# A change to a kernel

A Trainium2 kernel in raw Bass. Each change is traced through the code before it is run; then its result is given, and at the end why.

## The inputs

From the reference program:

~~~python
kernel_name = 'mk_seq_postln_d2_jaxref_r8_f1b02a'
~~~

The reference program's inputs, by name, type and shape:

~~~text
L0_attn_x: float32 [4, 1024, 128]
L0_attn_mask: int32 [4, 256]
L0_attn_Wq: float32 [128, 128]
L0_attn_bq: float32 [128]
L0_attn_Wk: float32 [128, 128]
L0_attn_bk: float32 [128]
L0_attn_Wv: float32 [128, 128]
L0_attn_bv: float32 [128]
L0_attn_Wo: float32 [128, 128]
L0_attn_bo: float32 [128]
L0_ffn_Wq: float32 [128, 2560]
L0_ffn_Wkv: float32 [128, 5120]
L0_ffn_Ws: float32 [128, 40]
L0_ffn_Wd: float32 [128, 40]
L0_ffn_Wo: float32 [64, 640]
L1_attn_Wq: float32 [128, 128]
L1_attn_bq: float32 [128]
L1_attn_Wk: float32 [128, 128]
L1_attn_bk: float32 [128]
L1_attn_Wv: float32 [128, 128]
L1_attn_bv: float32 [128]
L1_attn_Wo: float32 [128, 128]
L1_attn_bo: float32 [128]
L1_ffn_w_r: float32 [128, 1]
L1_ffn_b_r: float32 [1]
L1_ffn_W1: float32 [128, 512]
L1_ffn_b1: float32 [512]
L1_ffn_W2: float32 [512, 128]
L1_ffn_b2: float32 [128]
~~~

## The kernel

This version passes the check below. Parts that the changes do not touch are left out, as marked.

~~~python
import concourse.bass as bass
from concourse import mybir
from contextlib import ExitStack, nullcontext
F32 = mybir.dt.float32
F32R = mybir.dt.float32r
BF16 = mybir.dt.bfloat16
I32 = mybir.dt.int32
ALU = mybir.AluOpType
ACT = mybir.ActivationFunctionType
AX = mybir.AxisListType
P = 128
B, T, D = 4, 1024, 128
NT = T // P
HALF = 512
LN_EPS = 1e-5
H = 16
HD = D // H
ONE = 1
class Steps:
    def __init__(self, eng, sem, base=0):
        self.eng, self.sem, self.base, self.n = eng, sem, base, 0
    def done(self, ins):
        ins.then_inc(self.sem, 1)
        self.n += 1
        return ins
# ... lines 26 to 95 left out
def linear_attention(nc, x_dram, out, ps, ident, I):
    ctx = ExitStack()
    with ctx:
        sb = lambda name, shape, dt=F32: ctx.enter_context(nc.sbuf_tensor(name, shape, dt))
        sems, sem = semaphores(nc, ctx, "a_")
        wq, wk, wv, wo = (sb(f"a_{n}", [P, D]) for n in ("wq", "wk", "wv", "wo"))
# ... lines 102 to 109 left out
        xs, xT = sb("a_xs", [P, NT, D]), sb("a_xT", [P, T])
        low, relu, expo = (sb(f"a_{n}", [P, 2, T]) for n in ("low", "relu", "expo"))
        q, k = sb("a_q", [P, T]), sb("a_k", [P, T])
        kv, scan, qscan = sb("a_kv", [P, T]), sb("a_scan", [P, 2, T]), sb("a_qscan", [P, 2, T])
        rden, vals = sb("a_rden", [P, T]), sb("a_vals", [P, T])
        xb, y = sb("a_xb", [P, NT, D]), sb("a_y", [P, NT, D])
        stats, mv, rs, tmp = sb("a_stats", [P, NT, 6]), sb("a_mv", [P, NT, 2]), sb("a_rs", [P, NT]), sb("a_tmp", [P, 2, NT])
        x_in, w_in, ones_rdy, reps, bias_ps, bias_sb = map(sem, ("x_in", "w_in", "ones", "reps", "bias_ps", "bias_sb"))
        xT_ps, xT_sb, qk_ps, low_rdy, exp_rdy, q_rdy = map(sem, ("xT_ps", "xT_sb", "qk_ps", "low", "exp", "q"))
        v_ps, kv_rdy, scan_rdy, qs_rdy, acc_ps = map(sem, ("v_ps", "kv", "scan", "qs", "acc_ps"))
        den_read, vals_rdy, o_ps, xb_rdy, y_rdy, steps = map(sem, ("den_read", "vals", "o_ps", "xb", "y", "steps"))
# ... lines 121 to 175 left out
        def _(pe):
            pe.wait_ge(w_in, W_IN)
            def turn_x(b):
# ... lines 179 to 181 left out
                last.then_inc(xT_ps, 1)
            def batch(b, more):
                pe.wait_ge(xT_sb, b + 1)
# ... lines 185 to 210 left out
                pe.wait_ge(vals_rdy, b + 1)
# ... lines 212 to 220 left out
            nc.tensor.matmul(ps[:, 1, 0:D], ones[0:1, 0:P], rows[:, 1, :], start=True, stop=True).then_inc(bias_ps, 1)
# ... lines 222 to 226 left out
        def _(dve):
# ... lines 228 to 231 left out
            nc.vector.tensor_copy(bo_all[:, :], ps[:, 1, 0:D]).then_inc(bias_sb, 1)
# ... lines 233 to 239 left out
            def batch(b, first):
                norm = iter(()) if first else norm_parts(b - 1)
                st = Steps(dve, steps, b * V_STEPS)
                for j, (src, bias) in enumerate(((q_ps, bq), (k_ps, bk))):
                    dve.wait_ge(qk_ps, 2 * b + j + 1)
                    nc.vector.tensor_scalar(low[:, j, :], src, bias[:, 0:1], 0.0, ALU.add, ALU.min).then_inc(low_rdy, 1)
                    st.done(nc.vector.tensor_scalar(relu[:, j, :], src, bias[:, 0:1], 0.0, ALU.add, ALU.max))
                st.settle()
                for j, dst in enumerate((q, k)):
                    dve.wait_ge(exp_rdy, 2 * b + j + 1)
                    nc.vector.tensor_tensor(dst[:, :], relu[:, j, :], expo[:, j, :], ALU.add).then_inc(q_rdy, 1)
                dve.wait_ge(q_rdy, 2 * b + 2)
                for j in range(NJ):
                    if j >= 1:
                        dve.wait_ge(v_ps, b * HD + j)
                        nc.vector.scalar_tensor_tensor(kv[:, :], vb_ps[(j - 1) % 2], bv_col[:, j - 1:j], k[:, :], ALU.add, ALU.mult).then_inc(kv_rdy, 1)
# ... lines 256 to 258 left out
                    nc.vector.tensor_tensor_scan(scan[:, j % 2, :], ones[:, :], (k if j == 0 else kv)[:, :], 0.0, ALU.mult, ALU.add).then_inc(scan_rdy, 1)
# ... lines 260 to 273 left out
                nc.vector.tensor_tensor(vals[:, :], num_ps, rden[:, :], ALU.mult).then_inc(vals_rdy, 1)
                dve.wait_ge(o_ps, b + 1)
                dve.wait_ge(xb_rdy, b + 1)
                nc.vector.tensor_tensor(y[:, :, :].rearrange("p t c -> p (t c)"), o2_ps, xb[:, :, :].rearrange("p t c -> p (t c)"), ALU.add).then_inc(y_rdy, 1)
                assert st.n == V_STEPS, st.n
            batch(0, True)
            with dve.Fori(1, B) as b:
                batch(b, False)
            for _ in norm_parts(B - 1):
                pass
# ... lines 284 to 290 stand in the diff
    ctx = ExitStack()
# ... lines 292 to 310 stand in the diff
        probs = sb("probs", [P, 4, T])
        psum = sb("psum", [P, 2, T])
        acc, sums = sb("acc", [P, HALF]), sb("sums", [P, 2 * P])
        o = sb("o", [P, NT, DH])
        share, z = sb("share", [P, NT, E, DH]), sb("z", [P, NT, E, DH])
        zT = sb("zT", [P, 2, 3, P])
        y = xT[:, :].rearrange("p (t c) -> p t c", t=NT)
        stats, mv, rs, tmp = sb("stats", [P, NT, 6]), sb("mv", [P, NT, 2]), sb("rs", [P, NT]), sb("tmp", [P, 2, NT])
        recips, good, total = sb("recips", [P, B * NH * NT]), sb("good", [P, 1]), sb("total", [1, 1])
        ok = share[:, :, :, :].rearrange("p t e d -> p (t e d)")[:, 0:B * NH * NT]
        judged = sem("judged")
        if with_max:
            mx, neg_max = sb("mx", [P, NT]), sb("neg_max", [1, T])
            max_ps, max_rdy, neg_ps, neg_rdy = map(sem, ("max_ps", "max", "neg_ps", "neg"))
# ... lines 325 to 332 stand in the diff
        share_rdy, zT_ps, zT_sb, y_rdy, steps = map(sem, ("share_rdy", "zT_ps", "zT_sb", "y_rdy", "steps"))
        z_rdy = [sem("z_rdy0"), sem("z_rdy1")]
        norm_steps = sem("norm_steps")
        proj_b = [ps[:, 0, :], ps[:, 1, :]]
        turn_b, acc_b = ps[:, 2, :], ps[:, 3, :]
        score_b = [ps[:, i:i + 2, :].rearrange("p a n -> p (a n)") for i in (4, 6)]
# ... lines 339 to 353 stand in the diff
                    period(b * NH + h, b, h, h % 2,
                           share=(b - 1, NH - 1) if h == 0 else (b, h - 1),
                           ahead=(h + 2) % NH,
                           start=first and h == 0,
                           has_next=not (last and h == NH - 1),
                           projecting=not (last and h >= NH - 2),
                           project_out=h == 1 and not first,
                           splitting=not (last and h + 3 >= NH),
                           norm_last=h in (2, 3) and not first,
                           gates_next=h in (3, 4, 5) and not last,
                           new_x=h == NH - 2 and not last)
            batches(eng, batch)
        ctx.callback(clear_semaphores, nc, sems)
        block = ctx.enter_context(nc.Block())
# ... lines 368 to 395 stand in the diff
            with only_if(pool, redo):
                pool.sem_inc(psum_rdy, PSUM0)
                pool.sem_inc(share_rdy, SHARE0)
                nc.gpsimd.memset(ones[:, :], 1.0).then_inc(clear, 1)
                nc.gpsimd.memset(beats[:, :, :, :], 0.0).then_inc(clear, 1)
                def low_weights(n, par):
                    pool.wait_ge(w_high, n + 1)
                    nc.gpsimd.tensor_tensor(w[:, par, 1, :, :], raw_w[:, par, :, :], w[:, par, 0, :, :].bitcast(F32), ALU.subtract).then_inc(w_low, 1)
                def add_probs(n, par, i):
# ... lines 405 to 411 left out
                    nc.gpsimd.tensor_tensor(psum[:, par, :], prev, probs[:, i % 4, :], ALU.add).then_inc(psum_rdy, 1)
                def gated_share(n, b, h):
# ... lines 414 to 416 left out
                    nc.gpsimd.tensor_tensor(share[:, :, :, :], o[:, :, :].unsqueeze(2).broadcast_to([P, NT, E, DH]),
                                            picked_of(b, h).unsqueeze(3).broadcast_to([P, NT, E, DH]), ALU.mult).then_inc(share_rdy, 1)
# ... lines 419 to 427 left out
                def residual(b):
                    pool.wait_ge(zT_sb, Z_COPIES * (b + 1))
                    nc.gpsimd.tensor_tensor(y, y, x[:, bass.ds(b * NT, NT), :], ALU.add).then_inc(y_rdy, 1)
# ... lines 431 to 433 left out
                gated_share(B * NH - 1, B - 1, NH - 1)
                residual(B - 1)
        @block.scalar
        def _(act):
            with only_if(act, redo):
                nc.scalar.preload_act_table(ACT.Exp)
                act.sem_inc(exp_rdy, EXP0)
# ... lines 441 to 447 stand in the diff
                def turned_x(b, r):
                    act.wait_ge(xT_ps, 2 * b + r + 1)
                    if r == 0 and not (isinstance(b, int) and b == 0):
                        act.wait_ge(x_low, 2 * b)
                        act.wait_ge(norm_steps, ONE + NORM_STEPS * (b - 1))
                    lo, hi = HALVES[r]
# ... lines 454 to 460 stand in the diff
                        act.wait_ge(proj_ps, U * NH * b)
                    for lo, hi in HALVES:
                        nc.scalar.copy(xh[:, lo:hi], xT[:, lo:hi]).then_inc(x_high, 1)
                def high_part(n, par, r):
# ... lines 465 to 473 stand in the diff
                    nc.scalar.copy(acc[:, :], acc_b).then_inc(acc_sb, 1)
                def copy_sums(n):
                    act.wait_ge(sum_ps, SUM0 + n + 1)
                    act.wait_ge(sumT_ps, SUMT0 + n)
                    nc.scalar.copy(sums[:, :], turn_b[:, 0:2 * P]).then_inc(sum_sb, 1)
                def copy_z(b, t):
                    act.wait_ge(zT_ps, ZT0 + (NT + 1) * b + t + 1)
                    if t < NT:
                        nc.scalar.copy(zT[:, t % 2, 0:2, :], turn_b[:, 0:2 * P].rearrange("p (k c) -> p k c", k=2)).then_inc(zT_sb, 1)
                        nc.scalar.copy(zT[0:DH, t % 2, 2, :], turn_b[0:DH, 2 * P:3 * P]).then_inc(zT_sb, 1)
                    if t == 1:
                        act.wait_ge(norm_steps, ONE + NORM_STEPS * b)
                        act.wait_ge(x_low, 2 * (b + 1) if isinstance(b, int) and b == B - 1 else 2 * (b + 2))
                    if t:
                        nc.scalar.copy(y[:, t - 1, :], turn_b[:, 3 * P:4 * P]).then_inc(zT_sb, 1)
                def period(n, b, h, par, share, ahead, start, has_next, projecting, splitting, project_out, norm_last, gates_next, new_x):
                    for i in range(NT):
# ... lines 491 to 494 left out
                        if 3 <= i < 7 and has_next:
                            high_part(n + 1, 1 - par, i - 3)
                        act.wait_ge(score_ps, NT * n + i + 1)
# ... lines 498 to 503 stand in the diff
                            copy_values(n + 1, 1 - par)
                        if i == 4 and splitting:
# ... lines 506 to 513 left out
                    high_weights(n, n)
                for work in (turned_x, gate_exps):
                    for r in range(2):
# ... lines 517 to 522 stand in the diff
                run_periods(act, period)
                copy_acc(B * NH - 1)
                copy_sums(B * NH - 1)
# ... lines 526 to 528 left out
        def _(pe):
            with only_if(pe, redo):
                pe.sem_inc(pv_done, PV0)
                pe.sem_inc(sum_ps, SUM0)
                pe.sem_inc(sumT_ps, SUMT0)
                pe.sem_inc(accT_ps, ACCT0)
# ... lines 535 to 575 stand in the diff
                        pe.wait_ge(low_rdy, 4 * n + 4)
                        if with_max:
                            query_max(n, par)
# ... lines 579 to 602 left out
                def products(n, par, i):
                    pe.wait_ge(exp_rdy, EXP0 + NT * n + i + 1)
                    if i == 0:
                        pe.wait_ge(acc_sb, ACC0 + n)
                        pe.wait_ge(vals_rdy, VALS0 + n + 1)
# ... lines 608 to 626 left out
                def project_out_piece(b, t):
                    if t == 0:
                        for half in range(2):
                            pe.wait_ge(z_rdy[half], Z0 + NH * (b + 1))
# ... lines 631 to 643 left out
                def period(n, b, h, par, share, ahead, start, has_next, projecting, splitting, project_out, norm_last, gates_next, new_x):
                    for i in range(NT):
# ... lines 646 to 666 left out
                        if project_out or gates_next and h == 3 and i >= 4:
# ... lines 668 to 671 left out
                            if 3 <= i < 7:
                                pe.wait_ge(low_rdy, 4 * (n + 1) + i - 2)
                            if project_out:
# ... lines 675 to 682 stand in the diff
                pe.wait_ge(w_in, 16 * (2 + E))
                pe.wait_ge(clear, 2)
# ... lines 685 to 687 left out
                for n in range(2):
                    for t in range(NT):
                        project(n, n, t, x_of=0)
# ... lines 691 to 693 left out
                last_n = B * NH - 1
# ... lines 695 to 698 left out
                pe.wait_ge(o_rdy, O0 + B * NH)
# ... lines 700 to 706 left out
        def _(dve):
            with only_if(dve, redo):
                dve.sem_inc(mult, MULT0)
                dve.sem_inc(tok_rdy, TOK0)
# ... lines 711 to 714 left out
                def split_x(b):
                    for r, (lo, hi) in enumerate(HALVES):
                        dve.wait_ge(x_high, 2 * b + r + 1)
                        nc.vector.tensor_tensor(xl[:, lo:hi], xT[:, lo:hi], xh[:, lo:hi].bitcast(F32), ALU.subtract).then_inc(x_low, 1)
# ... lines 719 to 725 stand in the diff
                        st.done(nc.vector.reciprocal(gb[:, t:t + 2, :], gb[:, t:t + 2, :]))
                        yield
                    st.settle()
                    g = gb.rearrange("p t (g e) -> p (t g) e", e=E)
                    for e in range(E):
                        for lo, hi, op in ((0, e, ALU.is_ge), (e + 1, E, ALU.is_gt)):
                            if lo < hi:
                                st.done(nc.vector.tensor_tensor(beats[:, :, e, lo:hi], g[:, :, lo:hi], g[:, :, e:e + 1].broadcast_to([P, NT * NG, hi - lo]), op))
                        yield
                    st.settle()
                    for c in range(0, NT * NG, NT * NG // 4):
                        some = slice(c, c + NT * NG // 4)
                        st.done(nc.vector.reduce_sum(mask[:, some, :], beats[:, some, :, :], AX.X))
                        yield
# ... lines 740 to 766 stand in the diff
                    if r < 2:
                        nc.vector.tensor_tensor(kk[DH:P, par, lo:hi], turn_b[DH:P, :], kk[DH:P, par, lo:hi].bitcast(F32), ALU.subtract).then_inc(low_rdy, 1)
                    else:
                        nc.vector.tensor_tensor(ql[:, par, lo:hi], turn_b, qh[:, par, lo:hi].bitcast(F32), ALU.subtract).then_inc(low_rdy, 1)
                def reciprocals(n):
                    dve.wait_ge(sumT_ps, SUMT0 + n + 1)
                    nc.vector.reciprocal(recips[:, bass.ds(n * NT, NT)].rearrange("p (j m) -> p j m", j=4), turn_b[:, 0:2 * P].rearrange("p (m j c) -> p j m c", m=2, j=4)[:, :, :, 0]).then_inc(recip_rdy, 1)
                def normalize(n):
# ... lines 775 to 777 left out
                    nc.vector.tensor_tensor(o[:, :, :].rearrange("p (f j) d -> p f j d", f=2), turn_b.rearrange("p (j f d) -> p f j d", j=4, f=2),
                                            recips[:, bass.ds(n * NT, NT)].rearrange("p (f j) -> p f j", f=2).unsqueeze(3).broadcast_to([P, 2, 4, DH]), ALU.mult).then_inc(o_rdy, 1)
                def add_share(half, n, b, first_head):
# ... lines 781 to 786 left out
                    else:
                        nc.vector.tensor_tensor(zf, zf, sf, ALU.add).then_inc(z_rdy[half], 1)
# ... lines 789 to 794 left out
                def max_rows(n):
                    for qt in range(NT):
                        dve.wait_ge(max_ps, NT * n + qt + 1)
                        nc.vector.reduce_max(mx[:, qt:qt + 1], score_b[qt % 2], AX.X).then_inc(max_rdy, 1)
                    for half, (lo, hi) in enumerate(HALVES):
                        dve.wait_ge(neg_ps, 2 * n + half + 1)
                        nc.vector.tensor_scalar(neg_max[:, lo:hi], turn_b[0:1, :], -1.0, None, ALU.mult).then_inc(neg_rdy, 1)
                def period(n, b, h, par, share, ahead, start, has_next, projecting, splitting, project_out, norm_last, gates_next, new_x):
# ... lines 803 to 806 left out
                    def between(i):
# ... lines 808 to 811 left out
                        if 3 <= i < 7 and has_next:
# ... lines 813 to 816 left out
                        waiting["norm"] = norm_parts(b - 1)
                    for i in range(NT):
# ... lines 819 to 827 stand in the diff
                            add_share(int(i == 7), n - 1, b, h == 1)
                        if norm_last and (i in (0, 2, 4, 6, 7) if h == 2 else i < 3):
# ... lines 830 to 842 left out
                for _ in gate_parts(0):
                    pass
# ... lines 845 to 851 stand in the diff
                    low_part(0, 0, r)
                run_periods(dve, period)
                last_n = B * NH - 1
# ... lines 855 to 860 left out
                if not with_max:
                    count_safe(nc, dve, judged, recips[:, :], ok, good)
                    raise_flag(nc, dve, judged, turn_b[0:1, 0:P], total, P * B * NH * NT, flag)
def rotary_attention(nc, x, out, ps, ident, I, redo, flag, tag):
    G = 4
    NG = H // G
# ... lines 867 to 877 left out
    with ctx:
        sb = lambda name, shape, dt=F32: ctx.enter_context(nc.sbuf_tensor(tag + name, shape, dt))
        sems, sem = semaphores(nc, ctx, tag)
        wq, wk, wv, wo, wq_sw, wk_sw = (sb(n, [P, D]) for n in ("wq", "wk", "wv", "wo", "wq_sw", "wk_sw"))
# ... lines 882 to 886 left out
        xs, xT, xb = sb("xs", [P, NT, D]), sb("xT", [P, T]), sb("xb", [P, NT, D])
        rot, part = sb("rot", [P, HALF]), sb("part", [P, HALF])
# ... lines 889 to 900 left out
        if with_max:
            mx, neg_max = sb("mx", [P, 2, NT]), sb("neg_max", [1, 2, T])
            max_ps, max_rdy, neg_ps, neg_rdy = map(sem, ("max_ps", "max", "neg_ps", "neg"))
        w_in, swapped, clear, bias_ps, bias_sb = map(sem, ("w_in", "swapped", "clear", "bias_ps", "bias_sb"))
        x_in, filled, used, rope_steps = map(sem, ("x_in", "filled", "used", "rope_steps"))
        xb_rdy, vg_rdy, laid_out, laid_first = map(sem, ("xb_rdy", "vg_rdy", "laid_out", "laid_first"))
        staged = [sem("staged0"), sem("staged1")]
        score_ps, exp_rdy, pv_done, acc_sb, accT_ps, recip_rdy, ao_rdy, norm_steps = map(sem, ("score_ps", "exp", "pv", "acc_sb", "accT_ps", "recip_rdy", "ao_rdy", "norm_steps"))
# ... lines 909 to 916 left out
        heads_dram = nc.dram_tensor(tag + "heads", [B, 2, H, 4, HD, T], F32).ap()
# ... lines 918 to 924 left out
        def pieces(b, first, last):
            at = {}
# ... lines 927 to 939 left out
        def _(sp):
            with only_if(sp, redo):
                sp.sem_inc(laid_out, ONE)
                sp.dma_start(xs[:, :, :], x[:, 0:NT, :]).then_inc(x_in, 16)
                for dst, src in ((wq, "L1_attn_Wq"), (wk, "L1_attn_Wk"), (wv, "L1_attn_Wv"), (wo, "L1_attn_Wo"), (cos, "cos"), (sin, "sin")):
                    sp.dma_start(dst[:, :], I[src]).then_inc(w_in, 16)
                for j, src in enumerate(("L1_attn_bq", "L1_attn_bk", "L1_attn_bv", "L1_attn_bo")):
                    sp.dma_start(rows[:, j, :], I[src].rearrange("(o n) -> o n", o=1)).then_inc(w_in, 16)
                def lay_out(b, groups, laid):
                    heads, rows = slice(groups[0] * G, groups[1] * G), slice(groups[0] * G * HD, groups[1] * G * HD)
                    for j in range(2):
                        sp.wait_ge(rope_steps, ROPE_STEPS * b + ROPE_STEPS // 2 * (j + 1))
                        for lo in range(2):
                            for c in ((2 * lo, 2 * lo + 1) if j == 0 else (lo, lo + 2)):
                                sp.dma_start(heads_dram[bass.ds(b, 1), j, heads, c, :, :].rearrange("b h d t -> (b h) d t"), split[rows, 2 * j + lo, :].bitcast(F32)).then_inc(laid, 16)
# ... lines 955 to 978 left out
        def _(pool):
            with only_if(pool, redo):
# ... lines 981 to 996 left out
                def batch(b, first, last):
                    pool.wait_ge(used, z_index(b, 0))
                    for g in range(NG):
                        pool.wait_ge(pv_done, ONE + VC * (b * NG + g))
                        for hh in range(G):
                            at = (g * G + hh) * HD
# ... lines 1003 to 1019 left out
        def _(pe):
            with only_if(pe, redo):
# ... lines 1022 to 1096 left out
                def products(b, i):
# ... lines 1098 to 1101 left out
                    for s in range(2):
                        for half in range(2):
                            at = 64 * s + 32 * half
# ... lines 1105 to 1118 left out
                def batch(b, first, last):
                    at = pieces(b, first, last)
# ... lines 1121 to 1138 left out
        def _(dve):
            with only_if(dve, redo):
# ... lines 1141 to 1194 left out
                def normalize(b, pair):
# ... lines 1196 to 1201 left out
                    for s in range(2):
                        at = pair * 2 * HD + s * HD
# ... lines 1204 to 1209 left out
                def batch(b, first, last):
                    at = pieces(b, first, last)
# ... lines 1212 to 1233 left out
def depth_ffn(nc, x, out_dram, ps, ident, I):
# ... lines 1235 to 1238 left out
    with ctx:
        sb = lambda name, shape, dt=F32: ctx.enter_context(nc.sbuf_tensor("d_" + name, shape, dt))
        sems, sem = semaphores(nc, ctx, "d_")
# ... lines 1242 to 1244 left out
        xs, xT = sb("xs", [P, NT, D]), sb("xT", [P, T])
# ... lines 1246 to 1250 left out
        w_in, wr_rdy, x_in, x_used, xT_ps, xT_sb = map(sem, ("w_in", "wr", "x_in", "x_used", "xT_ps", "xT_sb"))
        row_ps, row_sb, col_ps, col_sb = map(sem, ("row_ps", "row_sb", "col_ps", "col_sb"))
        hid_ps, hid_sb, blk_ps, blk_sb, blkT_ps = map(sem, ("hid_ps", "hid_sb", "blk_ps", "blk_sb", "blkT_ps"))
        y_rdy, out_rdy, out_done, steps = map(sem, ("y", "out", "out_done", "steps"))
# ... lines 1255 to 1303 left out
        def _(pe):
            pe.sem_inc(blk_ps, ONE)
            pe.sem_inc(xT_ps, ONE)
            pe.wait_ge(w_in, W_IN)
            pe.wait_ge(wr_rdy, 1)
            with pe.Fori(0, B) as b:
                pe.wait_ge(x_in, 16 * b + 16)
# ... lines 1311 to 1313 left out
                last.then_inc(xT_ps, 1)
                pe.wait_ge(xT_sb, b + 1)
# ... lines 1316 to 1341 left out
        def _(dve):
# ... lines 1343 to 1345 left out
            with dve.Fori(0, B) as b:
# ... lines 1347 to 1350 left out
                for t in range(NT):
                    if t >= 2:
                        dve.wait_ge(steps, b * V_STEPS + t - 1)
# ... lines 1354 to 1358 left out
                dve.wait_ge(x_in, 16 * b + 16)
# ... lines 1360 to 1379 left out
def program(nc, I, out_dram):
    ctx = ExitStack()
    with ctx:
        ps = ctx.enter_context(nc.psum_tensor("banks", [P, 8, HALF], F32))
        ident = ctx.enter_context(nc.sbuf_tensor("ident", [P, P], F32))
# ... lines 1385 to 1388 left out
        for attention, x, y, tag in ((switch_attention, r1, r2, "b"), (rotary_attention, r2, r1, "c")):
            attention(nc, x, y, ps, ident, I, None, flag, tag + "_")
            attention(nc, x, y, ps, ident, I, flag, flag, tag + "_redo_")
        depth_ffn(nc, r1, out_dram, ps, ident, I)
def constants():
    import numpy as np
    ident = np.eye(P, dtype=np.float32)
    row, col = np.arange(P)[:, None], np.arange(P)[None, :]
    same_head = row // HD == col // HD
    sel = np.stack([same_head & (col % HD == m) for m in range(HD)] + [same_head], axis=1).astype(np.float32)
    inv = (1.0 / np.float32(10000.0) ** (np.arange(0, HD, 2, dtype=np.float32) / HD)).astype(np.float32)
    freqs = np.arange(T, dtype=np.float32)[:, None] * inv[None, :]
    ang = np.concatenate((freqs, freqs), axis=-1)[:, ::2].astype(np.float64)
    pair = np.arange(D) % HD // 2
# ... lines 1403 to 1408 stand in the diff
          "L1_attn_Wo", "L1_attn_bo", "L1_ffn_w_r", "L1_ffn_b_r", "L1_ffn_W1", "L1_ffn_b1",
          "L1_ffn_W2", "L1_ffn_b2")
def kernel(**inputs):
    import numpy as _np
    import concourse.bacc as _bacc
    from concourse import mybir as _mybir
    from concourse.bass_utils import run_bass_kernel_spmd as _run
# ... lines 1416 to 1421 stand in the diff
        arrays[f"in_{name}"] = a
        aps[name] = nc.dram_tensor(f"in_{name}", a.shape, _mybir.dt.from_np(a.dtype), kind="ExternalInput").ap()
    out = nc.dram_tensor("out", (B, T, D), F32, kind="ExternalOutput").ap()
# ... lines 1425 to 1427 left out
~~~

## The check

Each version is built for the chip and then run in the instruction-level simulator with its race detector on. The run must end, and the outputs must be finite and agree with the reference within bounds. A version can fail by a data race, a semaphore race, a deadlock, NaN or inf, wrong values, a read of memory that it has not written, or a refusal by the build. The simulator fills memory that was never written with NaN and refuses most reads of bytes that still belong to an earlier tile.

## Change 1, to the kernel above

~~~diff
--- before.py
+++ after.py
@@ -284,7 +284,9 @@
 def switch_attention(nc, x, out, ps, ident, I, redo, flag, tag):
     NH, E, DH, TOP = 8, 5, 64, 3
     ED = E * DH
-    U = 3 * NT
+    U = 2 * NT
+    HD2 = DH // 2
+    HALF_W = 3 * HD2 * E
     NG = 2 * NH
     HALVES = ((0, HALF), (HALF, T))
     with_max = redo is not None
@@ -292,19 +294,20 @@
     with ctx:
         sb = lambda name, shape, dt=F32: ctx.enter_context(nc.sbuf_tensor(tag + name, shape, dt))
         sems, sem = semaphores(nc, ctx, tag)
-        w = sb("w", [P, 2, 2, 3, ED], F32R)
-        raw_w = sb("raw_w", [P, 2, 3, ED])
+        w = sb("w", [P, 2, 2, 2, HALF_W], F32R)
+        raw_w = sb("raw_w", [P, 2, 2, HALF_W])
         wg = sb("wg", [P, NG * E])
         wo = sb("wo", [P, 3, D])
         ones = sb("ones", [P, P])
-        xs, xT = sb("xs", [P, NT, D]), sb("xT", [P, T])
+        xT = sb("xT", [P, T])
         xh, xl = sb("xh", [P, T], F32R), sb("xl", [P, T], F32R)
-        gate = sb("gate", [P, B, NT, NG * E])
-        beats = sb("beats", [P, NT * NG, E, E])
+        gate = sb("gate", [P, NT, NG * E])
+        g15 = sb("g15", [P, 2, NT, NH, 3, E])
+        beats = sb("beats", [P, NT * NG, E, E], BF16)
         mask = sb("mask", [P, NT * NG, E])
-        picked = sb("picked", [P, B, NT, NH * E], BF16)
-        gated = sb("gated", [P, 2, 3, ED])
-        tok = sb("tok", [P, 2, NT, 3, DH])
+        picked = sb("picked", [P, 2, NT, NH * E], BF16)
+        gated = sb("gated", [P, 2, 2, HALF_W])
+        tok = sb("tok", [P, 2, NT, 5, DH])
         kk = sb("kk", [P, 2, T], F32R)
         qh, ql = sb("qh", [P, 2, T], F32R), sb("ql", [P, 2, T], F32R)
         vals = sb("vals", [P, 2, NT, DH])
@@ -325,8 +328,8 @@
         w_in, clear = sem("w_in"), sem("clear")
         raw_in = [sem("raw_in0"), sem("raw_in1")]
         w_high, w_low = sem("w_high"), sem("w_low")
-        x_in, xT_ps, xT_sb, x_high, x_low, gate_ps, gate_exp = map(sem, ("x_in", "xT_ps", "xT_sb", "x_high", "x_low", "gate_ps", "gate_exp"))
-        proj_ps, mult, tok_rdy = map(sem, ("proj_ps", "mult", "tok_rdy"))
+        xT_ps, xT_sb, x_high, x_low, gate_ps, gate_exp = map(sem, ("xT_ps", "xT_sb", "x_high", "x_low", "gate_ps", "gate_exp"))
+        proj_ps, mult, tok_rdy, pairs_rdy = map(sem, ("proj_ps", "mult", "tok_rdy", "pairs_rdy"))
         turn_ps, high_rdy, low_rdy, vals_rdy = map(sem, ("turn_ps", "high", "low", "vals_rdy"))
         score_ps, exp_rdy, pv_done, psum_rdy = map(sem, ("score_ps", "exp", "pv", "psum_rdy"))
         acc_sb, sum_ps, sum_sb, sumT_ps, recip_rdy, accT_ps, o_rdy = map(sem, ("acc_sb", "sum_ps", "sum_sb", "sumT_ps", "recip_rdy", "accT_ps", "o_rdy"))
@@ -339,15 +342,13 @@
         MULT0, TOK0, VALS0, EXP0, PV0, PSUM0, SUM0 = 2, 2, 2, 2, 4, NT - 1, 2
         ACC0 = ACCT0 = SUMT0 = O0 = SHARE0 = Z0 = ZT0 = 1
         NORM_STEPS = LN_STEPS + 1
-        GATE_STEPS = 2 + 4 + 2 * (E - 1) + 4 + 1 + 3
+        GATE_STEPS = 2 + 4 + 2 * (E - 1) + 4 + 1 + 4
         Z_COPIES = 3 * NT
         def picked_of(b, h):
-            return picked[:, bass.ds(b, 1), :, h * E:(h + 1) * E].rearrange("p b t e -> p (b t) e")
+            return picked[:, b % 2, :, h * E:(h + 1) * E]
         def batches(eng, body):
-            body(0, True, False)
-            with eng.Fori(1, B - 1) as b:
-                body(b, False, False)
-            body(B - 1, False, True)
+            for b in range(B):
+                body(b, b == 0, b == B - 1)
         def run_periods(eng, period):
             def batch(b, first, last):
                 for h in range(NH):
@@ -368,28 +369,21 @@
         @block.sync
         def _(sp):
             with only_if(sp, redo):
-                sp.dma_start(xs[:, :, :], x[:, 0:NT, :]).then_inc(x_in, 16)
                 sp.dma_start(wg[:, 0:NH * E], I["L0_ffn_Ws"]).then_inc(w_in, 16)
                 sp.dma_start(wg[:, NH * E:], I["L0_ffn_Wd"]).then_inc(w_in, 16)
                 for e in range(E):
                     at = DH * (e % 2)
                     sp.dma_start(wo[at:at + DH, e // 2, :], I["L0_ffn_Wo"][:, e * D:(e + 1) * D]).then_inc(w_in, 16)
-                wq_h = I["L0_ffn_Wq"].rearrange("c (h n) -> h c n", h=NH)
-                wkv_h = I["L0_ffn_Wkv"].rearrange("c (j h n) -> h c j n", j=2, h=NH)
                 def weights(n, h):
                     if not (isinstance(n, int) and n < 2):
                         sp.wait_ge(w_low, n - 1)
-                    sp.dma_start(raw_w[:, h % 2, 0, :], wq_h[h]).then_inc(raw_in[h % 2], 16)
-                    sp.dma_start(raw_w[:, h % 2, 1:3, :], wkv_h[h]).then_inc(raw_in[h % 2], 16)
+                    sp.dma_start(raw_w[:, h % 2, :, :], I["L0_ffn_W"][h]).then_inc(raw_in[h % 2], 16)
                 for n in range(3):
                     weights(n, n)
                 def batch(b, first, last):
                     for h in range(NH):
                         if not (last and h + 3 >= NH):
                             weights(b * NH + h + 3, (h + 3) % NH)
-                        if h == 1 and not last:
-                            sp.wait_ge(xT_ps, 2 * (b + 1))
-                            sp.dma_start(xs[:, :, :], x[:, bass.ds((b + 1) * NT, NT), :]).then_inc(x_in, 16)
                 batches(sp, batch)
         @block.gpsimd
         def _(pool):
@@ -441,7 +435,7 @@
                 act.sem_inc(vals_rdy, VALS0)
                 act.sem_inc(acc_sb, ACC0)
                 def high_weights(n, par):
-                    act.wait_ge(raw_in[par], 16 * (n - par) + 32)
+                    act.wait_ge(raw_in[par], 8 * (n - par) + 16)
                     if not (isinstance(n, int) and n < 2):
                         act.wait_ge(proj_ps, U * (n - 1))
                     nc.scalar.copy(w[:, par, 0, :, :], raw_w[:, par, :, :]).then_inc(w_high, 1)
@@ -454,7 +448,9 @@
                     nc.scalar.copy(xT[:, lo:hi], turn_b).then_inc(xT_sb, 1)
                 def gate_exps(b, r):
                     act.wait_ge(gate_ps, 2 * b + r + 1)
-                    nc.scalar.activation(gate[:, bass.ds(b, 1), 4 * r:4 * r + 4, :].rearrange("p b t c -> p (b t) c"), turn_b[:, 0:4 * NG * E].rearrange("p (t c) -> p t c", t=4), ACT.Exp, scale=-1.0).then_inc(gate_exp, 1)
+                    if not (isinstance(b, int) and b == 0):
+                        act.wait_ge(steps, GATE_STEPS * b)
+                    nc.scalar.activation(gate[:, 4 * r:4 * r + 4, :], turn_b[:, 0:4 * NG * E].rearrange("p (t c) -> p t c", t=4), ACT.Exp, scale=-1.0).then_inc(gate_exp, 1)
                 def split_x(b):
                     act.wait_ge(xT_sb, 2 * b + 2)
                     if not (isinstance(b, int) and b == 0):
@@ -465,9 +461,12 @@
                     act.wait_ge(turn_ps, 4 * n + r + 1)
                     lo, hi = HALVES[r % 2]
                     nc.scalar.copy((kk if r < 2 else qh)[:, par, lo:hi], turn_b).then_inc(high_rdy, 1)
+                def copy_pairs(n, par):
+                    act.wait_ge(tok_rdy, TOK0 + NT * (n + 1))
+                    nc.scalar.copy(tok[:, par, :, 1:4:2, :], tok[:, par, :, 0:4:2, :]).then_inc(pairs_rdy, 1)
                 def copy_values(n, par):
                     act.wait_ge(tok_rdy, TOK0 + NT * (n + 1))
-                    nc.scalar.copy(vals[:, par, :, :], tok[:, par, :, 2, :]).then_inc(vals_rdy, 1)
+                    nc.scalar.copy(vals[:, par, :, :], tok[:, par, :, 4, :]).then_inc(vals_rdy, 1)
                 def copy_acc(n):
                     act.wait_ge(pv_done, PV0 + NT * (n + 1))
                     act.wait_ge(accT_ps, ACCT0 + n)
@@ -498,6 +497,8 @@
                         act.wait_ge(pv_done, PV0 + NT * n + i - 3)
                         act.wait_ge(psum_rdy, PSUM0 + (NT - 1) * n + (max(i - 4, 1) if i >= 4 else i - 3))
                         nc.scalar.activation(probs[:, i % 4, :], score_b[i % 2], ACT.Exp).then_inc(exp_rdy, 1)
+                        if i == 0 and has_next:
+                            copy_pairs(n + 1, 1 - par)
                         if i == 0 and not start:
                             copy_acc(n - 1)
                         if i == 2 and has_next:
@@ -517,6 +518,7 @@
                         work(0, r)
                 split_x(0)
                 high_weights(2, 0)
+                copy_pairs(0, 0)
                 for r in range(4):
                     high_part(0, 0, r)
                 copy_values(0, 0)
@@ -535,41 +537,38 @@
                 pe.sem_inc(zT_ps, ZT0)
                 def prepare(b, k):
                     r = k % 2
-                    if k == 0:
-                        pe.wait_ge(x_in, 16 * (b + 1))
                     if k == 2:
                         pe.wait_ge(xT_sb, 2 * b + 2)
                     for j in range(4):
                         t = 4 * r + j
                         if k < 2:
-                            last = nc.tensor.transpose(turn_b[:, j * P:(j + 1) * P], xs[:, t, :], ident[:, :])
+                            last = nc.tensor.transpose(turn_b[:, j * P:(j + 1) * P], x[:, b * NT + t, :], ident[:, :])
                         else:
                             last = nc.tensor.matmul(turn_b[:, j * NG * E:(j + 1) * NG * E], xT[:, t * P:(t + 1) * P], wg[:, :], start=True, stop=True)
                     last.then_inc(xT_ps if k < 2 else gate_ps, 1)
                 def prepared(b, k):
                     pe.wait_ge(xT_sb if k < 2 else gate_exp, 2 * b + k % 2 + 1)
-                def project(n, par, t, js=(0, 1, 2), x_of=None):
+                def project(n, par, t, js=(0, 1), x_of=None):
                     if t == 0 and 0 in js:
                         pe.wait_ge(w_low, n + 1)
                     if t % 4 == 0 and 0 in js and x_of is not None:
                         pe.wait_ge(x_low, 2 * x_of + t // 4 + 1)
                     for j in js:
-                        u = 3 * t + j
+                        u = 2 * t + j
                         pe.wait_ge(mult, MULT0 + U * n + u - 1)
                         for i, (a, part) in enumerate(((xh, 0), (xl, 0), (xh, 1))):
-                            last = nc.tensor.matmul(proj_b[u % 2][:, 0:ED], a[:, t * P:(t + 1) * P], w[:, par, part, j, :], start=(i == 0), stop=(i == 2))
+                            last = nc.tensor.matmul(proj_b[u % 2][:, 0:HALF_W], a[:, t * P:(t + 1) * P], w[:, par, part, j, :], start=(i == 0), stop=(i == 2))
                         last.then_inc(proj_ps, 1)
                 def turn(n, par, r):
                     lo_tile = 4 * (r % 2)
-                    pe.wait_ge(tok_rdy, TOK0 + NT * n + lo_tile + 4)
+                    pe.wait_ge(pairs_rdy, n + 1)
                     if r:
                         pe.wait_ge(low_rdy, 4 * n + r)
                     else:
                         pe.wait_ge(o_rdy, O0 + n - 1 if not (isinstance(n, int) and n == 0) else O0)
                     for j in range(4):
-                        src = tok[:, par, lo_tile + j, 1 if r < 2 else 0, :]
-                        for copy in range(2):
-                            last = nc.tensor.matmul(turn_b[copy * DH:(copy + 1) * DH, j * P:(j + 1) * P], src, ident[:, :], start=True, stop=True)
+                        at = 2 if r < 2 else 0
+                        last = nc.tensor.transpose(turn_b[:, j * P:(j + 1) * P], tok[:, par, lo_tile + j, at:at + 2, :].rearrange("p a d -> p (a d)"), ident[:, :])
                     last.then_inc(turn_ps, 1)
                 def scores(n, par, i):
                     if i == 0:
@@ -675,8 +674,6 @@
                                 project_out_piece(b - 1, i)
                             else:
                                 prepare(b + 1, i - 4)
-                        if projecting:
-                            project(n + 2, par, i, (2,))
                     if project_out:
                         pe.wait_ge(zT_sb, z_copied(b - 1, NT - 1))
                         project_out_piece(b - 1, NT)
@@ -719,7 +716,7 @@
                 def gate_parts(b):
                     st = Steps(dve, steps, GATE_STEPS * b)
                     dve.wait_ge(gate_exp, 2 * b + 2)
-                    gb = gate[:, bass.ds(b, 1), :, :].rearrange("p b t c -> p (b t) c")
+                    gb = gate[:, :, :]
                     st.done(nc.vector.tensor_scalar(gb, gb, 1.0, None, ALU.add))
                     st.settle_apart()
                     for t in range(0, NT, 2):
@@ -740,27 +737,30 @@
                     st.settle()
                     st.link(nc.vector.tensor_scalar(mask[:, :, :], mask[:, :, :], float(TOP), None, ALU.is_lt))
                     m = mask[:, :, :].rearrange("p (t s g) e -> p t s (g e)", t=NT, s=2)
-                    st.done(nc.vector.tensor_copy(picked[:, bass.ds(b, 1), :, :].rearrange("p b t c -> p (b t) c"), m[:, :, 1, :]))
+                    st.done(nc.vector.tensor_copy(picked[:, b % 2, :, :], m[:, :, 1, :]))
                     yield
-                    gs, gd = gb[:, :, 0:NH * E], gb[:, :, NH * E:]
-                    st.done(nc.vector.tensor_tensor(gs, gs, m[:, :, 0, :], ALU.mult))
-                    st.done(nc.vector.scalar_tensor_tensor(gd, gd, float(DH) ** -0.5, m[:, :, 1, :], ALU.mult, ALU.mult))
+                    by_head = lambda a: a.rearrange("p t (h e) -> p t h e", e=E)
+                    gs, gd = by_head(gb[:, :, 0:NH * E]), by_head(gb[:, :, NH * E:])
+                    laid = g15[:, b % 2, :, :, :, :]
+                    for j in (1, 2):
+                        st.done(nc.vector.tensor_tensor(laid[:, :, :, j, :], gs, by_head(m[:, :, 0, :]), ALU.mult))
+                    st.done(nc.vector.scalar_tensor_tensor(laid[:, :, :, 0, :], gd, float(DH) ** -0.5, by_head(m[:, :, 1, :]), ALU.mult, ALU.mult))
                     st.settle()
                     assert st.n == GATE_STEPS, st.n
                 def gate_part(n, b, h, t, j):
                     if j == 0:
                         dve.wait_ge(tok_rdy, TOK0 + NT * n + t - 1)
-                    u = 3 * t + j
+                    u = 2 * t + j
                     dve.wait_ge(proj_ps, U * n + u + 1)
-                    at = h * E + (NH * E if j == 0 else 0)
-                    g = gate[:, bass.ds(b, 1), t, at:at + E].rearrange("p b e -> p (b e)")
-                    nc.vector.tensor_tensor(gated[:, t % 2, j, :].rearrange("p (e d) -> p e d", e=E), proj_b[u % 2][:, 0:ED].rearrange("p (e d) -> p e d", e=E),
-                                            g.unsqueeze(2).broadcast_to([P, E, DH]), ALU.mult).then_inc(mult, 1)
+                    g = g15[:, b % 2, t, h, :, :]
+                    shape = lambda a: a.rearrange("p (j d e) -> p j d e", j=3, e=E)
+                    nc.vector.tensor_tensor(shape(gated[:, t % 2, j, :]), shape(proj_b[u % 2][:, 0:HALF_W]),
+                                            g.unsqueeze(2).broadcast_to([P, 3, HD2, E]), ALU.mult).then_inc(mult, 1)
                 def sum_experts(n, par, t):
-                    dve.wait_ge(mult, MULT0 + U * n + 3 * t + 3)
+                    dve.wait_ge(mult, MULT0 + U * n + 2 * t + 2)
                     if t == 0:
                         dve.wait_ge(vals_rdy, VALS0 + n - 1)
-                    nc.vector.tensor_reduce(tok[:, par, t, :, :], gated[:, t % 2, :, :].rearrange("p j (e d) -> p j d e", e=E), AX.X, ALU.add).then_inc(tok_rdy, 1)
+                    nc.vector.tensor_reduce(tok[:, par, t, 0:5:2, :].rearrange("p j (f d) -> p f j d", f=2), gated[:, t % 2, :, :].rearrange("p f (j d e) -> p f j d e", j=3, e=E), AX.X, ALU.add).then_inc(tok_rdy, 1)
                 def low_part(n, par, r):
                     dve.wait_ge(high_rdy, 4 * n + r + 1)
                     lo, hi = HALVES[r % 2]
@@ -819,9 +819,9 @@
                         if not projecting:
                             between(i)
                         if projecting:
-                            for j in range(3):
+                            for j in range(2):
                                 gate_part(n + 2, b + 1 if h >= NH - 2 else b, ahead, i, j)
-                                if j == (0 if i == 2 else 1):
+                                if j == (1 if i == 1 else 0):
                                     between(i)
                             sum_experts(n + 2, par, i)
                         if not start and i in (5, 7) and not project_out:
@@ -845,7 +845,7 @@
                 split_x(0)
                 for n in range(2):
                     for t in range(NT):
-                        for j in range(3):
+                        for j in range(2):
                             gate_part(n, 0, n, t, j)
                         sum_experts(n, n, t)
                 for r in range(4):
@@ -1403,6 +1403,13 @@
     cos = np.cos(ang)[:, pair].T.astype(np.float32)
     sin = (np.sin(ang)[:, pair] * np.where(np.arange(D) % 2 == 0, -1, 1)).T.astype(np.float32)
     return {"ident": ident, "sel": sel, "cos": np.ascontiguousarray(cos), "sin": np.ascontiguousarray(sin)}
+def switch_weights(wq, wkv):
+    import numpy as np
+    c, heads, experts, dh = 128, 8, 5, 64
+    q = np.asarray(wq).reshape(c, 1, heads, experts, dh)
+    kv = np.asarray(wkv).reshape(c, 2, heads, experts, dh)
+    every = np.concatenate([q, kv], axis=1).reshape(c, 3, heads, experts, 2, dh // 2)
+    return np.ascontiguousarray(every.transpose(2, 0, 4, 1, 5, 3).reshape(heads, c, 2, 3 * dh // 2 * experts))
 _NAMES = ("L0_attn_x", "L0_attn_Wq", "L0_attn_bq", "L0_attn_Wk", "L0_attn_bk", "L0_attn_Wv", "L0_attn_bv",
           "L0_attn_Wo", "L0_attn_bo", "L0_ffn_Wq", "L0_ffn_Wkv", "L0_ffn_Ws", "L0_ffn_Wd", "L0_ffn_Wo",
           "L1_attn_Wq", "L1_attn_bq", "L1_attn_Wk", "L1_attn_bk", "L1_attn_Wv", "L1_attn_bv",
@@ -1416,6 +1423,7 @@
     nc = _bacc.Bacc("TRN2", target_bir_lowering=False, num_devices=1)
     arrays, aps = {}, {}
     given = {name: inputs[name] for name in _NAMES}
+    given["L0_ffn_W"] = switch_weights(given.pop("L0_ffn_Wq"), given.pop("L0_ffn_Wkv"))
     given.update(constants())
     for name, value in given.items():
         a = _np.ascontiguousarray(value)
~~~

### Trace

1. The diff in order.
 - Constants: `U` 24 to 16; new `HD2` = 32, `HALF_W` = 480.
 - Buffers: `w`, `raw_w`, `gated` recut into two halves of 480; `xs` gone; `gate` single; new `g15`; `beats` BF16; `picked` two slots; `tok` five slots per tile.
 - Semaphores: `x_in` gone, `pairs_rdy` new. `GATE_STEPS` +1.
 - `batches`: plain Python loop instead of `Fori`.
 - SP: one weight DMA per head, no `xs` loads.
 - ACT: `raw_in` threshold, `gate_exps` wait on `steps`, new `copy_pairs`, values from slot 4.
 - PE: transposes read `x`; `project` has two units; `turn` waits `pairs_rdy` and transposes a 128-wide pair; the third-unit call is gone.
 - DVE: gate layout, `gate_part`, `sum_experts`, position of `between`.
 - Host: `switch_weights`.

2. Host layout. `every` is (c, 3, heads, experts, 2, 32); `transpose(2, 0, 4, 1, 5, 3)` gives heads, c, f, j, d, e, reshaped to (8, 128, 2, 480). The kernel reads each half as `"p (j d e)"` with j=3, d=32, e=5, which is the same order. The old slicing `c (j h n)` with n = (e d) agrees with the reshapes of Wq and Wkv. `I["L0_ffn_W"][h]` is [128, 2, 480], as is `raw_w[:, h % 2, :, :]`. The two popped names are read in no other printed line.

3. Weight semaphores. Each head adds 16 to `raw_in[par]`. Threshold `8 * (n - par) + 16`: n=0 and 1 give 16, n=2 and 3 give 32, n=31 (par 1) gives 256, the 16th load of that slot. Are two loads on one semaphore ever in flight? `sp.wait_ge(w_low, n - 1)` holds load n until head n-2 was consumed, so no.

4. Projection banks. 480 fp32 are 1920 bytes, within one 2 KiB bank as the Trainium skill's PSUM page requires. Unit u waits `MULT0 + U*n + u - 1`: with the initial 2, real count U*n + u - 1, so unit u-2 has been read. U=16 is even, so bank parity carries over heads. For n=0, u=2 the wait is 3, one real multiplication: unit 0, same bank. DVE waits `U * n + u + 1`, which matches. The period's remaining `project` calls are left out; the removed one covered only `(2,)`, so units 0 and 1 remain with those.

5. `gate_part` operands. Out and PSUM in are [P, 3, 32, 5]; `g15[:, b % 2, t, h, :, :]` is [P, 3, 5] broadcast over 32: three free dims, legal. One input is PSUM. Slot 0 of `laid` holds gd × scale × mask 1 (query), slots 1 and 2 hold gs × mask 0, matching the old offsets for j.

6. `sum_experts`. Input `[P, 2, 3, 32, 5]`, output `tok[..., 0:5:2, :]` as [P, 2, 3, 32]. Is a four-free-dim input legal? The SBUF page describes a 4-D element layout beyond the partition, and the input is contiguous anyway; the output needs three dims. The wait `MULT0 + U*n + 2t + 2` is both units of t. Reuse of `gated[t % 2]` waits at j=0 for the sum of t-2.

7. `tok` slots. The sum writes 0, 2, 4; `copy_pairs` copies `0:4:2` (0, 2) to `1:4:2` (1, 3). `turn` reads 2:4 or 0:2, so every byte it reads is written. `pairs_rdy` gets one increment per head; head n waits n+1. `copy_pairs` waits all eight tiles, so tile sums are ordered before `turn` through it. The transpose output has the vector in partitions 0-63 and its copy in 64-127, as the two matmuls gave.

8. Overwrite of `tok`. Can head n+2 overwrite slot `par` while head n is still read? `turn(n)` runs in period n-1 ahead of `project(n+2)` on PE, whose matmuls complete in order by the tensor page; DVE's `proj_ps` wait covers those reads. `copy_pairs(n)` precedes that `turn` through `pairs_rdy`, and `copy_values(n)` is held by `vals_rdy`. `copy_pairs(n+2)` itself waits for sums that follow the same chain.

9. Does `copy_pairs` deadlock? In period 0 it waits for head 1, summed in the prologue. In period n it waits for head n+1, whose last sum is at i=7 of DVE's period n-1. That needs PE's period n-1 projections, none of which is seen needing ACT work after `exp(n,0)`. In the other direction, `turn(n+1,0)` already waits `O0 + n`, the normalization of head n-1, which needs `copy_acc(n-1)`, issued after `copy_pairs(n+1)` on ACT. The new wait adds no later point. Prologue: PE projects heads 0 and 1 and DVE sums them before `low_part`; ACT's `high_weights(2, 0)` needs `proj_ps` 16, then head 0 sums. This progresses.

10. Moved `between`. At most trips DVE has done unit 2t, so PE may reach the first unit of t+1 (needs 2t) and stops at the second. Formerly units 3t and 3t+1 were done and PE stopped at the second unit of t+1 also. At i=1 both units precede `between`, as before; at i=2 one unit precedes it, as before. Its body is partly left out; no tighter dependency appears.

11. `gate` in one slot. `gate_exps(b)` for b ≥ 1 waits `GATE_STEPS * b`, all steps of `gate_parts(0..b-1)`. Steps: 2 + 4 + 8 + 4 + 1, then a copy, two multiplies and one scaled multiply, 4: matches the constant, and base `GATE_STEPS * b` follows. `gate_parts(b)` needs `gate_exp`, so `steps` cannot run past while ACT waits. No cycle: those steps belong to the previous batch or the prologue.

12. `g15` and `picked` with `b % 2`. `gate_parts(b+1)` runs in h 4 and 5 of batch b and overwrites b-1. DVE's last read of `g15` for b-1 is at h=5 of batch b-1, and it is followed by `sum_experts` waits on `mult`. Pool's last read of `picked` for b-1 is the share handled in h=0 of batch b, which DVE's `add_share` consumes before h=3; its `share_rdy` wait is in left-out lines. The yields are unchanged in number, so the generator ends where it did, before h=6 reads the new gates after `st.settle()`.

13. `x` as PE operand. Pool's `residual` already takes `x[:, ...]` as an engine input, so `x` is in SBUF, and the plain copy into F32 `xs` fixes its type. Nothing in this block writes it; the removed DMA read it from block start. The `xs` reload and its `xT_ps` wait go together.

14. Precision and space. `beats` holds 0 or 1, exact in BF16, summed into F32 `mask`. Per partition: -4096 (`xs`) -7680 (`gate`) +7680 (`g15`) -6400 (`beats`) -1280 (`picked`) +8192 (`tok`) = -3584 bytes, a reduction.

15. Unrolling. All b and n are now integers; the printed `isinstance` special cases pick b=0 or n<2 only where the first trip needs no wait. `bass.ds` with integers was already used by the first and last bodies.

16. Weighing. No fault was found. The riskiest new access is `turn` reading copied slots 1 and 3, closed by `pe.wait_ge(pairs_rdy, n + 1)`. Remaining doubt lies in left-out scheduling lines and the reduce shape. The forecast is a pass.

Verdict before the run: it passes the check (chance of passing: 86 in 100).

### Result

The version passed the check. It also gave the right result on a Trainium2 chip.

## Why change 1 passed

A near version was refused by the build:

~~~text
AssertionError: ran out of SBUF while allocating tensor b_z (dt.float32[128, 8, 5, 64]); need 10240B, have 5632B (base=223712, top=229344)
  line 1433, in kernel: program(nc, aps, out)
  line 1390, in program: attention(nc, x, y, ps, ident, I, None, flag, tag + "_")
  line 318, in switch_attention: share, z = sb("share", [P, NT, E, DH]), sb("z", [P, NT, E, DH])
  line 295, in <lambda>: sb = lambda name, shape, dt=F32: ctx.enter_context(nc.sbuf_tensor(tag + name, shape, dt))
~~~

From that version to this one (the hunks that bear on the fault; 7 others are left out):

~~~diff
--- before.py
+++ after.py
@@ -300,13 +300,13 @@
         wo = sb("wo", [P, 3, D])
         ones = sb("ones", [P, P])
-        xs, xT = sb("xs", [P, NT, D]), sb("xT", [P, T])
+        xT = sb("xT", [P, T])
         xh, xl = sb("xh", [P, T], F32R), sb("xl", [P, T], F32R)
-        gate = sb("gate", [P, B, NT, NG * E])
-        g15 = sb("g15", [P, B, NT, NH, 3, E])
-        beats = sb("beats", [P, NT * NG, E, E])
+        gate = sb("gate", [P, NT, NG * E])
+        g15 = sb("g15", [P, 2, NT, NH, 3, E])
+        beats = sb("beats", [P, NT * NG, E, E], BF16)
         mask = sb("mask", [P, NT * NG, E])
-        picked = sb("picked", [P, B, NT, NH * E], BF16)
+        picked = sb("picked", [P, 2, NT, NH * E], BF16)
         gated = sb("gated", [P, 2, 2, HALF_W])
-        tok = sb("tok", [P, 2, NT, 3, DH])
+        tok = sb("tok", [P, 2, NT, 5, DH])
         kk = sb("kk", [P, 2, T], F32R)
         qh, ql = sb("qh", [P, 2, T], F32R), sb("ql", [P, 2, T], F32R)
@@ -346,10 +346,8 @@
         Z_COPIES = 3 * NT
         def picked_of(b, h):
-            return picked[:, bass.ds(b, 1), :, h * E:(h + 1) * E].rearrange("p b t e -> p (b t) e")
+            return picked[:, b % 2, :, h * E:(h + 1) * E]
         def batches(eng, body):
-            body(0, True, False)
-            with eng.Fori(1, B - 1) as b:
-                body(b, False, False)
-            body(B - 1, False, True)
+            for b in range(B):
+                body(b, b == 0, b == B - 1)
         def run_periods(eng, period):
             def batch(b, first, last):
@@ -372,5 +370,4 @@
         def _(sp):
             with only_if(sp, redo):
-                sp.dma_start(xs[:, :, :], x[:, 0:NT, :]).then_inc(x_in, 16)
                 sp.dma_start(wg[:, 0:NH * E], I["L0_ffn_Ws"]).then_inc(w_in, 16)
                 sp.dma_start(wg[:, NH * E:], I["L0_ffn_Wd"]).then_inc(w_in, 16)
@@ -388,7 +385,4 @@
                         if not (last and h + 3 >= NH):
                             weights(b * NH + h + 3, (h + 3) % NH)
-                        if h == 1 and not last:
-                            sp.wait_ge(xT_ps, 2 * (b + 1))
-                            sp.dma_start(xs[:, :, :], x[:, bass.ds((b + 1) * NT, NT), :]).then_inc(x_in, 16)
                 batches(sp, batch)
         @block.gpsimd
@@ -455,5 +449,7 @@
                 def gate_exps(b, r):
                     act.wait_ge(gate_ps, 2 * b + r + 1)
-                    nc.scalar.activation(gate[:, bass.ds(b, 1), 4 * r:4 * r + 4, :].rearrange("p b t c -> p (b t) c"), turn_b[:, 0:4 * NG * E].rearrange("p (t c) -> p t c", t=4), ACT.Exp, scale=-1.0).then_inc(gate_exp, 1)
+                    if not (isinstance(b, int) and b == 0):
+                        act.wait_ge(steps, GATE_STEPS * b)
+                    nc.scalar.activation(gate[:, 4 * r:4 * r + 4, :], turn_b[:, 0:4 * NG * E].rearrange("p (t c) -> p t c", t=4), ACT.Exp, scale=-1.0).then_inc(gate_exp, 1)
                 def split_x(b):
                     act.wait_ge(xT_sb, 2 * b + 2)
@@ -536,6 +538,4 @@
                 def prepare(b, k):
                     r = k % 2
-                    if k == 0:
-                        pe.wait_ge(x_in, 16 * (b + 1))
                     if k == 2:
                         pe.wait_ge(xT_sb, 2 * b + 2)
@@ -543,5 +543,5 @@
                         t = 4 * r + j
                         if k < 2:
-                            last = nc.tensor.transpose(turn_b[:, j * P:(j + 1) * P], xs[:, t, :], ident[:, :])
+                            last = nc.tensor.transpose(turn_b[:, j * P:(j + 1) * P], x[:, b * NT + t, :], ident[:, :])
                         else:
                             last = nc.tensor.matmul(turn_b[:, j * NG * E:(j + 1) * NG * E], xT[:, t * P:(t + 1) * P], wg[:, :], start=True, stop=True)
@@ -717,5 +717,5 @@
                     st = Steps(dve, steps, GATE_STEPS * b)
                     dve.wait_ge(gate_exp, 2 * b + 2)
-                    gb = gate[:, bass.ds(b, 1), :, :].rearrange("p b t c -> p (b t) c")
+                    gb = gate[:, :, :]
                     st.done(nc.vector.tensor_scalar(gb, gb, 1.0, None, ALU.add))
                     st.settle_apart()
@@ -738,9 +738,9 @@
                     st.link(nc.vector.tensor_scalar(mask[:, :, :], mask[:, :, :], float(TOP), None, ALU.is_lt))
                     m = mask[:, :, :].rearrange("p (t s g) e -> p t s (g e)", t=NT, s=2)
-                    st.done(nc.vector.tensor_copy(picked[:, bass.ds(b, 1), :, :].rearrange("p b t c -> p (b t) c"), m[:, :, 1, :]))
+                    st.done(nc.vector.tensor_copy(picked[:, b % 2, :, :], m[:, :, 1, :]))
                     yield
                     by_head = lambda a: a.rearrange("p t (h e) -> p t h e", e=E)
                     gs, gd = by_head(gb[:, :, 0:NH * E]), by_head(gb[:, :, NH * E:])
-                    laid = g15[:, bass.ds(b, 1), :, :, :, :].rearrange("p b t h j e -> p (b t) h j e")
+                    laid = g15[:, b % 2, :, :, :, :]
                     for j in (1, 2):
                         st.done(nc.vector.tensor_tensor(laid[:, :, :, j, :], gs, by_head(m[:, :, 0, :]), ALU.mult))
@@ -753,5 +753,5 @@
                     u = 2 * t + j
                     dve.wait_ge(proj_ps, U * n + u + 1)
-                    g = g15[:, bass.ds(b, 1), t, h, :, :].rearrange("p b j e -> p (b j) e")
+                    g = g15[:, b % 2, t, h, :, :]
                     shape = lambda a: a.rearrange("p (j d e) -> p j d e", j=3, e=E)
                     nc.vector.tensor_tensor(shape(gated[:, t % 2, j, :]), shape(proj_b[u % 2][:, 0:HALF_W]),
~~~

Space is where this change could most easily break, because it adds `g15` to a nearly full SBUF. The message decides it: at `b_z` the near version needed 10240 bytes per partition and had 5632.

Computed from the printed shapes, that version held `g15` for all B batches: 4 × 3840 = 15360 bytes. It kept `xs`, the four-batch `gate` and `picked`, and fp32 `beats`.

Here the removals are `xs` 4096, `gate` 7680, half of `g15` 7680, half of `beats` 6400 and half of `picked` 1280. `tok` grows by 8192, so 18944 bytes are freed. That leaves 24576 before `z`, and 14336 after it.

The cuts need reuse to be ordered. The one-slot `gate` is protected by `act.wait_ge(steps, GATE_STEPS * b)`: the previous batch's `gate_parts` has finished before the next Exp overwrites it. `g15` and `picked` alternate by `b % 2`, rewritten two batches later. `x` read directly by `nc.tensor.transpose` replaces `xs`. The duplicated `tok` slots that `turn` reads are ordered by `pe.wait_ge(pairs_rdy, n + 1)`. Removing any of these waits: not run.

The trace in hindsight. One statement is too wide: step 15 says that the printed `isinstance` cases pick b=0 or n<2, but `copy_z` also prints one for `b == B - 1`. The calls after the last body already passed that b as an integer, so their wait is unchanged. Step 14 decides the space risk. Its total recounts: -4096 - 7680 + 7680 - 6400 - 1280 + 8192 = -3584 against the passing kernel. The near version stood 15360 above that kernel, the size of a four-batch `g15`. Steps 11 and 12 close the reuse of the cut buffers, and step 13 the removal of `xs`. The result settles the reduce-shape doubt of step 6: the build took it, and the chip gave the right values. Steps 4, 9, 10 and 12 lean partly on left-out lines, such as the period's projections, the body of `between` and DVE's `share_rdy` wait.

To carry over. When a new per-batch SBUF tensor is paid for by cutting others to one or two slots, add up the bytes and then find, for each cut buffer, the wait that orders the last read of a slot before the next write to that same slot.
